# A change to a kernel

A Trainium2 kernel in raw Bass. Each change is traced through the code before it is run; then its result is given, and at the end why.

## The inputs

The reference program's inputs, by name, type and shape:

~~~text
x: float32 [8, 256, 512]
ctx_2048: float32 [8, 256, 512]
L0_attn_Wq: float32 [512, 2048]
L0_attn_Wk: float32 [512, 512]
L0_attn_Wv: float32 [512, 512]
L0_attn_Wo: float32 [2048, 512]
L0_attn_bo: float32 [512]
L0_xattn_ssm_kernel: float32 [32, 512]
L0_xattn_D: float32 [32]
L0_ffn_w_gate_up: float32 [4096, 512]
L0_ffn_w_proj: float32 [512, 2048]
~~~

## The kernel

This version passes the check below. Parts that the changes do not touch are left out, as marked.

~~~python
import itertools
from contextlib import ExitStack
import concourse.bass as bass
import numpy as np
from concourse import mybir
F32 = mybir.dt.float32
F16 = mybir.dt.float16
BF16 = mybir.dt.bfloat16
I32 = mybir.dt.int32
ALU = mybir.AluOpType
ACT = mybir.ActivationFunctionType
AX_X = mybir.AxisListType.X
AX_XY = mybir.AxisListType.XY
ABSMAX = bass.bass_isa.ReduceOp.absmax
P = 128
B, S, D = 8, 256, 512
TT = S // P
DB = D // P
NH, NG, DH = 32, 8, 64
REP = NH // NG
# ... lines 21 to 26 left out
KEY_UNITS = {0: 0, 5: 1}
QUERY_UNITS = {n: g for g, n in enumerate(n for n in range(UNITS) if n not in KEY_UNITS)}
# ... lines 29 to 32 left out
HM, HD = 32, 8
ND = HD // 2
NP = HD * ND + HD // 2
WRAP = HD + ND - 1
LB = D // P
HID = 4 * D
HB = HID // P
GROUP = 64
AHEAD = 4
WQT = (2 * HID * D + D * HID) // (P * 512) // B
# ... lines 43 to 45 left out
ACT_SCALE = 2.0 ** 8
# ... lines 47 to 61 left out
def decoder_layer(nc, x, ctx_pairs, wq, wk, wv, wo, bo, kern, dcoef, w_gu, w_p, rope_cos, rope_sin, key_bias, query_bias,
                  ident, out):
    x2_d = nc.dram_tensor("x2_scratch", (B * S, D), F32).ap()
# ... lines 65 to 75 left out
    with ExitStack() as stack:
        def sem(name):
            return stack.enter_context(nc.semaphore(name))
# ... lines 79 to 81 left out
        bank = stack.enter_context(nc.psum_tensor("bank", [P, 8, 512], F32))
        ident_s = sb("ident_s", [P, P])
        ln_stats = sb("ln_stats", [P, TT, 6])
        ln_mv = sb("ln_mv", [P, TT, 2])
# ... lines 86 to 90 left out
        with ExitStack() as p1:
# ... lines 92 to 126 left out
            dcol = sb1("dcol", [HM, 1])
# ... lines 128 to 132 left out
        with ExitStack() as p2:
            sb2 = sb_in(p2)
            x2r = sb2("x2r", [P, B * TT, D])
            hbuf = sb2("hbuf", [P, 2 * TT, D])
            ln2_var = sb2("ln2_var", [P, B * TT])
            ln2_rstd = sb2("ln2_rstd", [P, B * TT])
            kv = sb2("kv", [P, 2, LB * B, NP])
            cpair = sb2("cpair", [P, AHEAD, LB * B, WRAP])
            toep = sb2("toep", [P, AHEAD, D])
            outT = sb2("outT", [P, LB, B, HM, HD])
            with ExitStack() as p2a:
                sb2a = sb_in(p2a)
                qT = sb2a("qT", [P, LB, B, HM, WRAP])
                prod = sb2a("prod", [P, 2, LB * B, HD * HD])
                guT = sb2a("guT", [P, DB, 2 * HID], BF16)
                pT = sb2a("pT", [P, HB, D], BF16)
            with ExitStack() as p3:
                sb3 = sb_in(p3)
                stage = hbuf[:, TT:, :].rearrange("p a d -> p (a d)").rearrange("p (l s) -> p l s", l=LB)
# ... lines 152 to 159 stand in the diff
                rms = sb3("rms", [P, S // SQ])
# ... lines 161 to 166 stand in the diff
        wo_parts = region_o[:].bitcast(F16).rearrange("p (c v r n) -> p c v r n", v=2, c=O_PIECES, n=D)
        wo_hi = [wo_parts[:, c, 0] for c in range(O_PIECES)]
        wo_lo = [wo_parts[:, c, 1] for c in range(O_PIECES)]
        wo_slots = region_o[:].rearrange("p (c r n) -> p c r n", c=O_PIECES, n=D)
        wo_raw = ([wo_slots[:, c + O_SHIFT] for c in range(O_PIECES - O_SHIFT)]
                  + [wffn[:, 2 * c + 2:2 * c + 4, :] for c in range(O_SHIFT)])
        wk_raw = region_c[:, 0:DB * KV].rearrange("p (k n) -> p k n", k=DB)
        wv_raw = region_c[:, DB * KV:2 * DB * KV].rearrange("p (k n) -> p k n", k=DB)
# ... lines 175 to 177 left out
        bias_rows = slice(2 * HALF, 2 * HALF + BIAS_ROWS)
        biased = slice(0, 2 * HALF + BIAS_ROWS)
        key_bias_s = xres[:, 0, 0:S // 2].bitcast(F16)
        kpad = ctx_lo[0:HM, CB // 2:].rearrange("p c s -> p (c s)").bitcast(F32)[:, 0:P + D]
# ... lines 182 to 188 left out
        I_Q = (1, 2, 4, 5)
        TOP_AT = ((7, 0), (6, 0), (7, 2), (7, 3), (7, 0), (7, 1), (1, 0))
        q_cols = [slice(c * (NH * DH // Q_PIECES), (c + 1) * (NH * DH // Q_PIECES)) for c in range(Q_PIECES)]
        o_rows = [slice(c * (CB // O_PIECES), (c + 1) * (CB // O_PIECES)) for c in range(O_PIECES)]
        k_cols, v_cols = slice(NH * DH, NH * DH + KV), slice(NH * DH + KV, NH * DH + 2 * KV)
# ... lines 194 to 269 left out
        qT_free = sem("qT_free")
        h2_done = sem("h2_done")
        t2_filled = sem("t2_filled")
        qT_done = sem("qT_done")
# ... lines 274 to 279 stand in the diff
        ones_done = sem("ones_done")
        first_staged = sem("first_staged")
        first_mixed = sem("first_mixed")
        staged = sem("staged")
        to_filled = sem("to_filled")
        x3_done = sem("x3_done")
        h3_done = sem("h3_done")
# ... lines 287 to 304 left out
        out_stored = sem("out_stored")
        N_ROPE = 2
        QUANT_STORES = 16 * (1 + WQT - GUT)
        STEPS = NG + 2
# ... lines 309 to 315 stand in the diff
        QUANT_STEPS = 11
        THRESHOLDS, DIGITS = 4, 8
        TURN = 512
        GU_TURNS = 2 * HID // TURN
        TURNS = GU_TURNS + HID // TURN
        SC_BANKS, PV_BANKS, WO_BANKS = (0, 1, 2), (3, 6, 7), (4, 5)
        def unit_bank(n):
            return SC_BANKS[(n + 2) % 3] if n < EARLY else WO_BANKS[(n - EARLY) % 2]
        FIRST_BANKS = (2, 0, 1, 5, 6, 3, 4, 5, 4, 5)
# ... lines 325 to 334 left out
        def wait_apart(eng, signal, value):
            eng.wait_ge(signal, value)
            eng.sem_inc(passed, 1)
        block = stack.enter_context(nc.Block())
        @block.sync
        def _(sp):
# ... lines 341 to 356 left out
            def load_piece(n, dst, src):
                sp.dma_start(dst, src).then_inc(w_in[n], 16)
            sp.dma_start(ident_s[:], ident).then_inc(ident_in, 16)
# ... lines 360 to 425 left out
            def load_head(h, p):
                src = bass.AP(kpad_d.tensor, h * (P + D) + 1, [[1, P], [1, D]])
                sp.dma_start(toep[:, p, :], src).then_inc(toep_in[p], 16)
                sp.dma_start(cpair[:, p], ctx_pairs[h]).then_inc(toep_in[p], 16)
# ... lines 430 to 460 left out
            def load_x2(tiles):
                rows = x2_d[tiles.start * P:tiles.stop * P]
                sp.dma_start(x2r[:, tiles, :], rows.rearrange("(n p) d -> p n d", p=P)).then_inc(x2r_in, 16)
# ... lines 464 to 468 left out
            sp.wait_ge(y_filled, 1)
            for h in range(2, AHEAD):
                load_head(h, h)
            with sp.Fori(0, HM // AHEAD - 1) as n:
                for p in range(AHEAD):
                    sp.wait_ge(y_filled, AHEAD * n + p + 1)
                    load_head(AHEAD * n + p + AHEAD, p)
            with sp.Fori(0, B - 1) as b:
                sp.wait_ge(y_done, TT * (b + 1))
                sp.dma_start(out_t[b], x2r[:, bass.ds(TT * b, TT), :]).then_inc(out_stored, 16)
            for i in range(TT):
                sp.wait_ge(y_done, TT * (B - 1) + i + 1)
                sp.dma_start(out_t[B - 1, :, i, :], x2r[:, TT * (B - 1) + i, :]).then_inc(out_stored, 16)
            sp.wait_ge(out_stored, 16 * (B - 1 + TT))
        @block.tensor
        def _(pe):
            def split_product(dst, pairs, first, last):
                n = len(pairs)
                for k, ((lh, ll), (rh, rl)) in enumerate(pairs):
                    pe.matmul(dst, lh, rh, start=first and k == 0, stop=False)
                    pe.matmul(dst, lh, rl, start=False, stop=False)
                    mm = pe.matmul(dst, ll, rh, start=False, stop=last and k == n - 1)
                return mm
            def turn(b, i, to=0):
                pe.wait_ge(ln_done, TT * b + i + 1)
                for k in range(DB):
                    mm = pe.transpose(bank[:, to + i, k * P:(k + 1) * P], xin[:, i, k * P:(k + 1) * P], ident_s[:])
                mm.then_inc(t_filled, 1)
# ... lines 497 to 499 left out
            def project(b, n, first=False, to=None):
# ... lines 501 to 514 left out
                col = NH * DH + 2 * P * KEY_UNITS[n] if n in KEY_UNITS else 2 * P * QUERY_UNITS[n]
                if to is None:
                    to = FIRST_BANKS[n] if first else unit_bank(n)
                for t in range(2):
                    mm = feature_tile(bank[:, to, t * S:(t + 1) * S], col + t * P)
                mm.then_inc(unit_filled, 1)
            def project_values(b, i, first):
# ... lines 522 to 525 left out
                mm = split_product(bank[:, WO_BANKS[i], :],
# ... lines 527 to 529 left out
                mm.then_inc(v_filled, 1)
            def scores(b, g, first=False):
# ... lines 532 to 548 left out
                both(bank[:, SC_BANKS[2], :], 1, slice(REP * g, REP * (g + 1)), slice(P, S)).then_inc(sc_filled, 1)
            def values(b, g, first):
# ... lines 551 to 558 left out
                for o in range(2):
# ... lines 560 to 563 left out
                    dst = bank[:, pv_bank(g, o), :].rearrange("p (h s) -> p h s", h=2)
                    pe.matmul(dst, v1[:, 0, g, :], sc_first[:, n, o:REP:2, :], start=True, stop=False)
                    mm = pe.matmul(dst[:, :, P:S], v1[:, 1, g, :], sc_second[:, n, o:REP:2, :], start=False, stop=True)
                    mm.then_inc(pv_filled, 1)
            def output(b, g):
                pe.wait_ge(ctx_lo_done, NG * b + g + 1)
                for i in range(TT) if g else reversed(range(TT)):
# ... lines 571 to 573 left out
                    mm = split_product(bank[:, WO_BANKS[i], :],
                                       [((ctx_hi[:, c, cols], ctx_lo[:, c, cols]), (wo_hi[g][:, c - 2 * g, :], wo_lo[g][:, c - 2 * g, :]))
                                        for c in (2 * g, 2 * g + 1)], g == 0, g == NG - 1)
                    if g == NG - 1:
                        mm.then_inc(wo_filled, 1)
# ... lines 579 to 601 left out
            def turn_x2(n):
# ... lines 603 to 605 left out
                for k in range(LB):
                    mm = pe.transpose(bank[:, x2_bank(n), k * P:(k + 1) * P], hbuf[:, n % (2 * TT), k * P:(k + 1) * P], ident_s[:])
                mm.then_inc(t2_filled, 1)
# ... lines 609 to 624 left out
            def top(n):
                where, part = TOP_AT[n]
                square, ones = square_and_ones(n)
# ... lines 628 to 635 left out
                pe.matmul(bank[:, where, part * P:(part + 1) * P], ones, square, start=True, stop=True).then_inc(top_filled, 1)
            def first_batch():
# ... lines 638 to 664 left out
                for step in range(2, STEPS):
# ... lines 666 to 675 left out
                    if 6 <= step < 6 + len(AHEAD_BANKS):
                        project(1, step - 6, to=AHEAD_BANKS[step - 6])
# ... lines 678 to 684 left out
                        pe.wait_ge(unit_turned, UNITS + len(AHEAD_BANKS))
                    for g in range(2 * (n - 3), 2 * (n - 2)):
                        pe.wait_ge(wo_lo_done, g + 1)
                        output(0, g)
            first_batch()
# ... lines 690 to 705 stand in the diff
            for n in range(X2_EARLY, B * TT):
                turn_x2(n)
            pe.wait_ge(qT_free, TT * B)
            pe.wait_ge(wo_undone, TT * B)
            convolve(1, 1)
# ... lines 711 to 729 stand in the diff
                    for k in range(DB):
                        mm = pe.transpose(bank[:, to + i, k * P:(k + 1) * P], hbuf[:, i, k * P:(k + 1) * P], ident_s[:])
                    mm.then_inc(t3_filled, 1)
            def up(b, p, n, guarded):
                if n == 0:
                    pe.wait_ge(h3_lo_done, TT * (b + 1))
                if guarded:
                    pe.wait_ge(hid_done, HB // 2 * b + n - 1)
                for half in range(2):
                    for t in range(2):
# ... lines 740 to 747 stand in the diff
                if not tail:
                    pe.wait_ge(y_done, TT * b)
                for t in range(2):
                    mm = pe.matmul(bank[:, 0 if tail else 4, 0:S], ones[:], sqsum[:, p, t * S:(t + 1) * S], start=(t == 0), stop=(t == 1))
                mm.then_inc(sum_filled, 1)
            def down(b, last=False, tail=False):
                hi, lo, to = (tail_hi, tail_lo, 6) if tail else (hn_hi, hn_lo, 4)
                for c in range(HB):
                    if c == TURN3_AT and not (last or tail):
                        turn_h3(b + 2)
                    if c == TAIL_SUM_AT and last:
# ... lines 759 to 761 left out
                    for i in range(TT) if not tail or c < TAIL_BOTH else ():
                        pe.matmul(bank[:, to + i, :], hi[:, c, i * P:(i + 1) * P], pT[:, c, :], start=(c == 0), stop=False)
                        mm = pe.matmul(bank[:, to + i, :], lo[:, c, i * P:(i + 1) * P], pT[:, c, :], start=False,
                                       stop=(c == HB - 1))
                        if c == HB - 1:
                            mm.then_inc(down_filled, 1)
                for i in range(TT) if tail else ():
                    for c in range(TAIL_BOTH, HB):
                        pe.matmul(bank[:, to + i, :], hi[:, c, i * P:(i + 1) * P], pT[:, c, :], start=False, stop=False)
                        mm = pe.matmul(bank[:, to + i, :], lo[:, c, i * P:(i + 1) * P], pT[:, c, :], start=False,
                                       stop=(c == HB - 1))
                    mm.then_inc(down_filled, 1)
            def ffn(b, p, first=False, last=False):
                for n in range(HB // 2):
                    up(b, p, n, not first or n >= 2)
                    if n == 1 and not first:
                        sum_squares(b - 1, 1 - p)
                    if n == (FIRST_OUT_AT if first else OUT_AT) and not last:
                        turn_out(b + 1)
                    if first and n == FIRST_TURN3_AT:
# ... lines 782 to 791 stand in the diff
            with pe.Fori(1, B // 2 - 1) as i:
                ffn(2 * i, 0)
                ffn(2 * i + 1, 1)
            ffn(B - 2, 0)
            ffn(B - 1, 1, last=True)
            down(B - 1, tail=True)
        @block.scalar
        def _(act):
            def high(b, i, at=0):
                act.wait_ge(t_filled, TT * b + i + 1)
                act.activation(hT_hi[:, :, i * P:(i + 1) * P], bank[:, at + i, :].rearrange("p (k s) -> p k s", k=DB),
                               ACT.Copy, scale=ACT_SCALE).then_inc(hT_hi_done, 1)
            def take_values(b, i):
                act.wait_ge(v_filled, TT * b + i + 1)
                act.activation(v1[:, i, :, 0:DH], bank[:, WO_BANKS[i], :].rearrange("p (g c) -> p g c", g=NG),
# ... lines 807 to 827 left out
            def take_sums(b, g, first):
                for o in range(2):
# ... lines 830 to 832 left out
                    last = act.copy(rsum[o * DH:(o + 1) * DH], bank[DH:P, pv_bank(g, o), :])
                last.then_inc(sums_copied, 1)
# ... lines 835 to 847 left out
            def spread(f, what, dst, step, part):
                rows = slice(part * (WQT // 2), (part + 1) * (WQT // 2))
# ... lines 850 to 886 left out
            def take_x2(n):
# ... lines 888 to 890 left out
                dst = qT[:, :, n // TT, heads, :]
                act.copy(dst[:, :, :, 0:HD], src)
                act.copy(dst[:, :, :, HD:WRAP], src[:, :, :, 0:WRAP - HD]).then_inc(qT_free, 1)
# ... lines 894 to 921 left out
            def sum_rows(n):
# ... lines 923 to 926 left out
                act.activation(square_and_ones(n)[0], ident_s[:], ACT.Copy, scale=wmax[:, n:n + 1]).then_inc(row_squared, 1)
# ... lines 928 to 988 left out
            with act.Fori(1, B - 1) as b:
# ... lines 990 to 992 left out
            for n in range(TURNS):
                act.wait_ge(y_filled, n * (HM // TURNS) + 2)
                if n:
                    act.wait_ge(tern_in, 16 * n)
                if n < GU_TURNS:
                    rows = slice(n * TURN, (n + 1) * TURN)
                    act.dma_start_transpose(guT[:, :, rows], guq_d[rows]).then_inc(tern_in, 16)
                else:
                    cols = slice((n - GU_TURNS) * TURN, (n - GU_TURNS + 1) * TURN)
                    act.dma_start_transpose(pT[:, cols.start // P:cols.stop // P, :], pq_d[:, cols]).then_inc(tern_in, 16)
            def stage_out(b):
                act.copy(stage.rearrange("p l (h r) -> p l h r", r=HD),
                         outT[:, :, bass.ds(b, 1), :, :].rearrange("p l a h r -> p l (a h) r")).then_inc(staged, 1)
# ... lines 1006 to 1012 stand in the diff
                if n >= 2 or not first:
                    act.wait_ge(sqsum_done, HB // 2 * b + n - 1)
                act.activation(square[:, n % 2], hid[:, p, 2 * n:2 * n + 2, :].rearrange("p a s -> p (a s)"),
                               ACT.Square).then_inc(square_done, 1)
            def high_hidden(b, p, q, hi=hn_hi):
# ... lines 1018 to 1029 stand in the diff
                        high_hidden(b - 1, 1 - p, n - 2)
                    if first and n == FIRST_TURN3_AT:
                        high3(b + 1, 1 - p)
                square_of(b, p, HB // 2 - 1, first)
                if not first and not last:
                    high3(b + 1, 1 - p)
            def stage_first(i):
                heads = slice(i * (HM // TT), (i + 1) * (HM // TT))
                act.copy(stage.rearrange("p l (h r) -> p l h r", r=HD)[:, :, heads, :],
# ... lines 1039 to 1048 stand in the diff
                ffn(2 * i, 0)
                ffn(2 * i + 1, 1)
            ffn(B - 2, 0)
            ffn(B - 1, 1, last=True)
            for q in range(4):
                high_hidden(B - 1, 1, q, tail_hi)
        @block.vector
        def _(dve):
            def statistics(src, i, n, mv):
                dve.bn_stats(ln_stats[:, i, :], src).then_inc(ln_step, 1)
                wait_apart(dve, ln_step, 2 * n + 1)
                dve.bn_aggr(mv, ln_stats[:, i, :]).then_inc(ln_step, 1)
            def standardise(dst, src, i, n, done):
                dve.wait_ge(rstd_done, n + 1)
                dve.tensor_scalar(dst, src, ln_mv[:, i, 0:1], ln_rstd[:, i:i + 1], ALU.subtract, ALU.mult).then_inc(done, 1)
            def prepare(b, at):
                dve.wait_ge(xin_in, 16 * (b + 1))
                for i in range(TT):
                    statistics(xin[:, i, :], i, at + i, ln_mv[:, i, :])
            def prepared(b):
                for i in range(TT):
                    standardise(xin[:, i, :], xin[:, i, :], i, b, ln_done)
            def low(b, i, at=0):
                dve.wait_ge(hT_hi_done, TT * b + i + 1)
                dve.scalar_tensor_tensor(hT_lo[:, :, i * P:(i + 1) * P], bank[:, at + i, :].rearrange("p (k s) -> p k s", k=DB),
                                         ACT_SCALE, hT_hi[:, :, i * P:(i + 1) * P], ALU.mult, ALU.subtract
                                         ).then_inc(hT_lo_done, 1)
            def rotate(b, n, first=False, to=None):
                if to is None:
                    to = FIRST_BANKS[n] if first else unit_bank(n)
                src = bank[:, to, :].rearrange("p (a s) -> p a s", a=2)
# ... lines 1080 to 1083 left out
                dve.tensor_tensor(slot[:, 0], src, cos_s[:].unsqueeze(1).to_broadcast([P, 2, S]), ALU.mult)
                dve.tensor_tensor(slot[:, 1], src[:, ::-1, :], sin_s[:], ALU.mult).then_inc(unit_turned, 1)
            def normalise(b, g, first):
# ... lines 1087 to 1100 left out
                for o in range(2):
                    rows = slice(o * DH, (o + 1) * DH)
                    dve.tensor_tensor(ctx32[rows, g % 2].rearrange("p h s -> p (h s)"), bank[0:DH, pv_bank(g, o), :],
                                      rsumT[rows], ALU.mult).then_inc(pv_free, 1)
            def output(b, i, dst=None):
# ... lines 1106 to 1112 left out
                dve.tensor_tensor(xres[:, i, :] if dst is None else dst, xres[:, i, :], scratch, ALU.add).then_inc(x2_ready, 1)
# ... lines 1114 to 1117 left out
            def square(n):
                dve.wait_ge(wmax_done, 1 if n == I_K else 2)
                dve.tensor_scalar(square_and_ones(n)[0], ident_s[:], wmax[:, n:n + 1], None, ALU.mult).then_inc(squared, 1)
            def find_scale(n):
                one = slice(n, n + 1)
# ... lines 1123 to 1125 left out
                dve.tensor_reduce(wtop[:, one], bank[:, where, part * P:(part + 1) * P], AX_X, ALU.max).then_inc(wscale_step, 1)
                dve.wait_ge(wscale_step, step + 1)
                floor = 2.0 ** -50 if n in (I_V, I_O) else W_FLOOR
                if n != I_K:
# ... lines 1130 to 1132 left out
                    dve.tensor_scalar(wpow[:, one], wpow[:, one], ROOT_BIAS, floor, ALU.mult, ALU.max).then_inc(wscale_step, 1)
                else:
# ... lines 1135 to 1137 left out
                    dve.tensor_scalar(wpow[:, one], wpow[:, one], floor, 2.0 ** 100, ALU.max, ALU.min).then_inc(wscale_step, 1)
                dve.wait_ge(wscale_step, step + 3)
                dve.reciprocal(winv[:, one], wpow[:, one]).then_inc(wscale_step, 1)
                dve.wait_ge(wscale_step, step + 4)
                dve.tensor_scalar(wscale[:, one], winv[:, one], W_TOP, None, ALU.mult).then_inc(wscale_step, 1)
            def low_weight(n):
                raw, hi, lo = WEIGHTS[n]
                dve.wait_ge(w_hi_done, n + 1)
                dve.scalar_tensor_tensor(lo, raw, wscale[:, n:n + 1], hi, ALU.mult, ALU.subtract).then_inc(w_lo_done, 1)
            def lay_bias(c):
                by = 1.0 / (QK_DOWN * ACT_SCALE * W_TOP) ** 2
                q, one = slice(I_Q[c], I_Q[c] + 1), slice(c, c + 1)
                dve.wait_ge(wscale_step, SCALE_STEPS * (I_Q[c] + 1))
                dve.tensor_scalar(cap_scale[:, one], wpow[:, I_K:I_K + 1], wpow[:, q], by / (DH ** 0.5 * CAP),
                                  ALU.mult, ALU.mult).then_inc(undo_done, 1)
                dve.tensor_scalar(dist_scale[:, one], winv[:, I_K:I_K + 1], winv[:, q], 1.0 / (by * BIAS_SCALE),
                                  ALU.mult, ALU.mult).then_inc(undo_done, 1)
# ... lines 1155 to 1157 left out
                dve.tensor_scalar(k_low[bias_rows, 2 * c:2 * c + 2], key_bias_s[bias_rows].unsqueeze(1).to_broadcast([BIAS_ROWS, 2, S]),
                                  dist_scale[bias_rows, one], None, ALU.mult).then_inc(bias_done, 1)
# ... lines 1160 to 1174 left out
            def find_thresholds(f):
# ... lines 1176 to 1180 left out
                dve.tensor_scalar(gscale[:], gsum[:], 1.0 / GROUP, 1e-8, ALU.mult, ALU.max).then_inc(quant_step, 1)
                dve.wait_ge(quant_step, base + 2)
                dve.tensor_scalar(gthr[:], gscale[:], 257.0 / 512.0, None, ALU.mult).then_inc(quant_step, 1)
# ... lines 1184 to 1189 left out
            def find_below(f, cut=w_cut):
                base = QUANT_STEPS * f + THRESHOLDS
                dve.wait_ge(quant_step, base + 1)
                dve.tensor_tensor(cut, w_bf[:], cut, ALU.add).then_inc(quant_step, 1)
# ... lines 1194 to 1196 left out
                dve.tensor_tensor(w_ternary, w_ternary, cut, ALU.subtract).then_inc(quant_step, 1)
            def scale_digits(f, part, direct=None):
                base = QUANT_STEPS * f + DIGITS
                dve.wait_ge(quant_step, base + part)
                if direct is not None:
                    digits = w_ternary.rearrange("p t (n c) -> p t n c", c=GROUP)
                    dve.tensor_tensor(digits, digits, direct, ALU.mult).then_inc(quant_step, 1)
                elif part == 0:
                    dve.wait_ge(spread_done, 4 * f + 4)
                    dve.tensor_tensor(w_ternary, w_ternary, w_by, ALU.mult).then_inc(quant_step, 1)
                elif part == 1:
                    dve.tensor_tensor(w_by, w_ternary, w_bf[:], ALU.subtract).then_inc(quant_step, 1)
                else:
                    dve.tensor_tensor(w_ternary, w_bf[:], w_by, ALU.add).then_inc(quant_step, 1)
# ... lines 1211 to 1249 left out
            def standardise_x2(n):
# ... lines 1251 to 1257 left out
                dve.tensor_scalar(hbuf[:, n % (2 * TT), :], x2r[:, n, :], ln2_mv[:, n, 0:1], ln2_rstd[:, n:n + 1],
                                  ALU.subtract, ALU.mult).then_inc(h2_done, 1)
# ... lines 1260 to 1302 left out
            def first_batch():
# ... lines 1304 to 1336 left out
                dve.tensor_tensor(kpad[:, P:P + 1], kpad[:, P:P + 1], dcol[:], ALU.add).then_inc(kpad_step, 1)
# ... lines 1338 to 1342 left out
                for step in range(2, STEPS):
# ... lines 1344 to 1347 left out
                    if step == NG + 1:
                        find_scale(I_O)
                        dve.wait_ge(wscale_step, SCALE_STEPS * I_O + 3)
                        dve.tensor_scalar(undo_o[:], wpow[:, I_V:I_V + 1], wpow[:, I_O:I_O + 1],
                                          1.0 / (ACT_SCALE * W_TOP * W_TOP * V_DOWN), ALU.mult, ALU.mult).then_inc(undo_done, 1)
# ... lines 1353 to 1366 left out
                    if 6 <= step < 6 + len(AHEAD_BANKS):
                        rotate(1, step - 6, to=AHEAD_BANKS[step - 6])
# ... lines 1369 to 1388 left out
            first_batch()
            with dve.Fori(1, B - 1) as b:
                attend(b)
            last_batch()
# ... lines 1393 to 1398 stand in the diff
                mix_ahead(h, p, slice(0, LB * B)).then_inc(y_free, 1)
            def views(h, p, b):
                y = bank[:, 4 * p:4 * p + 4, :].rearrange("p l (b x) -> p (l b) x", b=B)
                q = qT[:, :, :, bass.ds(h, 1), :].rearrange("p l b a r -> p (l b) (a r)")
                return y[:, b], q[:, b], prod[:, p, b]
            def windows(v, offset, by):
# ... lines 1405 to 1411 stand in the diff
                                  same, ALU.mult)
                opposite = windows(y, ND * HD, [[1, ND]])
                dve.tensor_tensor(windows(slots, behind, [[HD + 1, ND]]), opposite, windows(q, ND, [[1, ND]]), ALU.mult)
                dve.tensor_tensor(windows(slots, HD * HD - ND, [[1, ND]]), opposite, windows(q, 0, [[1, ND]]), ALU.mult)
            def mix_ahead(h, p, b):
                y, q, slots = views(h, p, b)
                ahead = [[HD, ND], [1, HD]]
                return dve.tensor_tensor(windows(slots, 0, ahead), windows(y, 0, ahead), windows(q, 0, [[1, ND], [1, HD]]), ALU.mult)
            def gather(h, p, b=slice(0, LB * B), terms=ND):
                if terms == ND:
                    dve.wait_ge(halved, h + 1)
                slots = views(h, p, b)[2]
                out = outT[:, :, :, bass.ds(h, 1), :].rearrange("p l b a r -> p (l b) (a r)")[:, b]
                return dve.tensor_reduce(out, windows(slots, 0, [[1, HD], [HD, terms]]), AX_X, ALU.add)
            mix(0, 0, first=True)
            mix(1, 1, first=True)
            gather(0, 0).then_inc(mix_done, 1)
            with dve.Fori(1, HM // 2 - 1) as hp:
                for p in range(2):
# ... lines 1431 to 1453 stand in the diff
                dve.scalar_tensor_tensor(hid[:, p, 2 * n:2 * n + 2, :].rearrange("p a s -> p (a s)"), bank[:, 2 + n % 2, :],
                                         1.0 / ACT_SCALE, silu[:, n % 2], ALU.mult, ALU.mult).then_inc(hid_done, 1)
            def mean_square(b, at=4):
                dve.wait_ge(sum_filled, b + 1)
                dve.transpose(sumT[:], bank[:, at, 0:S]).then_inc(sum_turned, 1)
                wait_apart(dve, sum_turned, b + 1)
                dve.tensor_scalar(mean[:], sumT[:].rearrange("p (n c) -> p n c", c=SQ)[:, :, 0], 1.0 / (HID * ACT_SCALE ** 2),
                                  RMS_EPS / ACT_SCALE ** 2, ALU.mult, ALU.add).then_inc(mean_done, 1)
# ... lines 1462 to 1464 left out
            def scaled(b, p, q):
# ... lines 1466 to 1469 left out
                dve.tensor_tensor(h, h, rmsT[:].unsqueeze(1).to_broadcast([P, 4, S]), ALU.mult).then_inc(hn_done, 1)
            def low_hidden(b, p, q, hi=hn_hi, lo=hn_lo):
                dve.wait_ge(hn_hi_done, 4 * b + q + 1)
                rows = slice(4 * q, 4 * q + 4)
                dve.tensor_tensor(lo[:, rows, :], hid[:, p, rows, :], hi[:, rows, :], ALU.subtract).then_inc(hn_lo_done, 1)
            def finish(b, at=4):
                for i in range(TT):
                    tok = x2r[:, bass.ds(TT * b + i, 1), :].rearrange("p a d -> p (a d)")
                    dve.wait_ge(down_filled, TT * b + i + 1)
                    dve.scalar_tensor_tensor(tok, bank[:, at + i, :], 1.0 / ACT_SCALE, tok, ALU.mult, ALU.add).then_inc(y_done, 1)
            def ffn(b, p, first=False, last=False):
                for n in range(HB // 2):
                    if first and n == FIRST_OUT_AT + 1:
                        residual(b + 1)
                    if first and n == FIRST_OUT_AT + 2:
                        residual_standardised(b + 1)
                    if first and n == FIRST_TURN3_AT + 1:
                        low3(b + 1, 1 - p)
                    if n == 2 and not first:
                        spread_rms(b - 1)
# ... lines 1490 to 1495 stand in the diff
                        mean_square(b - 1)
                if not first and not last:
                    residual(b + 1)
                    residual_standardised(b + 1)
                    low3(b + 1, 1 - p)
# ... lines 1501 to 1521 stand in the diff
                ffn(2 * i, 0)
                ffn(2 * i + 1, 1)
            ffn(B - 2, 0)
            ffn(B - 1, 1, last=True)
            mean_square(B - 1, at=0)
# ... lines 1527 to 1532 left out
            finish(B - 1, at=6)
        @block.gpsimd
        def _(pool):
            def deviation(n, steps=None, mv=ln_mv, var=ln_var, rstd=ln_rstd, tiles=slice(0, TT)):
                wait_apart(pool, ln_step, 2 * TT * (n + 1) if steps is None else steps)
                v, r = var[:, tiles], rstd[:, tiles]
                pool.tensor_scalar(v, mv[:, tiles, 1], LN_EPS, None, ALU.add).then_inc(var_done, 1)
# ... lines 1540 to 1546 stand in the diff
                pool.tensor_tensor(slot[:, 0], slot[:, 0], slot[:, 1], ALU.add).then_inc(unit_summed, 1)
            def mask(b, g):
                wait_apart(pool, exp_done, NG * b + g + 1)
                for s in (sc_first[:, g % 3, :, 0:P], sc_second[:, g % 3]):
                    last = pool.affine_select(s, s, pattern=[[0, REP], [1, P]],
                                              compare_op=ALU.is_ge, fill=0.0, base=0, channel_multiplier=-1)
                last.then_inc(masked, 1)
            def low_ctx(b, g):
                pool.wait_ge(ctx_hi_done, NG * b + g + 1)
                pool.tensor_tensor(ctx_lo[:, 2 * g:2 * g + 2, :], ctx32[:, g % 2], ctx_hi[:, 2 * g:2 * g + 2, :],
                                   ALU.subtract).then_inc(ctx_lo_done, 1)
            def keep_x2(b, steps):
                wait_apart(pool, ln_step, steps)
                pool.tensor_copy(ln2_mv[:, bass.ds(TT * b, TT), :], x2_mv[:]).then_inc(x2_mv_done, 1)
            def attend(b):
                for step in range(STEPS):
# ... lines 1563 to 1568 left out
                    if step == 7:
                        keep_x2(b - 1, 4 * TT * b + 2 * TT)
                        deviation(b + 1, 4 * TT * b + 4 * TT)
# ... lines 1572 to 1575 left out
            def products(n):
                p = n % 2
                c = cpair[:, n]
                ahead = bass.AP(c.tensor, c.offset, [c.ap[0], [WRAP, LB * B], [1, ND], [1, HD]])
                here = c[:, :, 0:HD].unsqueeze(2).to_broadcast([P, LB * B, ND, HD])
                pool.tensor_tensor(kv[:, p, :, 0:ND * HD].rearrange("p c (n r) -> p c n r", r=HD), here, ahead, ALU.mult)
                pool.tensor_tensor(kv[:, p, :, ND * HD:NP], c[:, :, 0:ND], c[:, :, ND:HD], ALU.mult).then_inc(kv_ready, 1)
            def last_batch():
                b = B - 1
                early, rest = slice(0, X2_EARLY), slice(X2_EARLY, B * TT)
# ... lines 1586 to 1603 left out
            def first_batch():
# ... lines 1605 to 1617 left out
                for step in range(2, STEPS):
# ... lines 1619 to 1629 left out
                    if step == 2:
                        deviation(1, 4 * TT)
# ... lines 1632 to 1638 left out
            with pool.Fori(1, B - 1) as b:
                attend(b)
            last_batch()
            def halve(h, p):
                pool.wait_ge(y_free, h + 1)
                slots = prod[:, p]
                pool.tensor_tensor(slots[:, :, 0:ND * HD], slots[:, :, 0:ND * HD], slots[:, :, ND * HD:], ALU.add
                                   ).then_inc(halved, 1)
            for n in range(2, AHEAD):
                pool.wait_ge(toep_in[n], 32)
                pool.wait_ge(y_filled, n - 1)
                products(n)
                halve(n - 2, n % 2)
            with pool.Fori(1, HM // AHEAD) as q:
                for n in range(AHEAD):
                    pool.wait_ge(toep_in[n], 32 * (q + 1))
                    pool.wait_ge(y_filled, AHEAD * q + n - 1)
                    products(n)
                    halve(AHEAD * q + n - 2, n % 2)
            halve(HM - 2, 0)
            def accumulate(b, p, n):
# ... lines 1660 to 1662 left out
                else:
                    pool.wait_ge(sqsum_done, HB // 2 * b + n)
                    pool.tensor_tensor(sqsum[:, p], sqsum[:, p], square[:, n % 2], ALU.add).then_inc(sqsum_done, 1)
            def inverse_rms(b):
                pool.wait_ge(mean_done, b + 1)
                pool.tensor_tensor(rms[:], mean[:], exponent[:].to_broadcast([P, S // SQ]), ALU.pow).then_inc(rms_done, 1)
            def ffn(b, p, first=False, last=False):
                for n in range(HB // 2):
                    if n == (FIRST_OUT_AT + 1 if first else HB // 2 - 1) and not last:
                        deviation3(b + 1)
# ... lines 1673 to 1680 stand in the diff
                ffn(2 * i, 0)
                ffn(2 * i + 1, 1)
            ffn(B - 2, 0)
            ffn(B - 1, 1, last=True)
            inverse_rms(B - 1)
def shape_constants():
# ... lines 1687 to 1695 left out
    at = np.arange(S, dtype=np.float64) - S // 2
    slopes = np.array(SLOPES, dtype=np.float64)[:, None] * BIAS_SCALE * np.ones(S)
    query_bias = np.stack(pieces(slopes) + pieces(-slopes * at))
    key_bias = np.zeros((BIAS_ROWS, S), dtype=np.float16)
    key_bias[0:BIAS_ROWS // 2] = at
    key_bias[BIAS_ROWS // 2:BIAS_ROWS] = 1.0
    return cos, sin, key_bias, query_bias, np.eye(P, dtype=np.float32)
def kernel(x, ctx_2048, L0_attn_Wq, L0_attn_Wk, L0_attn_Wv, L0_attn_Wo, L0_attn_bo, L0_xattn_ssm_kernel, L0_xattn_D,
# ... lines 1704 to 1708 left out
    c = np.asarray(ctx_2048).reshape(B, HM, HD, LB, P).transpose(1, 4, 3, 0, 2)[:, ::-1]
    c = np.concatenate([c, c[..., 0:WRAP - HD]], axis=-1).reshape(HM, P, LB * B, WRAP)
# ... lines 1711 to 1723 left out
~~~

## The check

Each version is built for the chip and then run in the instruction-level simulator with its race detector on. The run must end, and the outputs must be finite and agree with the reference within bounds. A version can fail by a data race, a semaphore race, a deadlock, NaN or inf, wrong values, a read of memory that it has not written, or a refusal by the build. The simulator fills memory that was never written with NaN and refuses most reads of bytes that still belong to an earlier tile. The race detector takes semaphore waits and drains, with what follows from them, as order. Queue order serves between TensorE's matmuls and transposes, except in the row-tile case below; on another engine it does not order a compute instruction's write after an earlier compute instruction's read, whatever the distance. It also counts as data races, when nothing orders them, two engines on one PSUM bank and 32-partition quadrant, reads included; two matmuls from different row tiles of one tiling mode into one bank and quadrant; and two Pool instructions in which different Q7 cores both read or both write the same 16 partitions, the cores being counted from each operand's start partition. A wait on an engine's compute instruction covers its earlier compute instructions. Most reads of SBUF or PSUM bytes last written under another tensor's name are refused, padding included.

## Change 1, to the kernel above

~~~diff
--- before.py
+++ after.py
@@ -152,8 +152,8 @@
                 hid = sb3("hid", [P, 2, HB, S])
                 hn_hi = sb3("hn_hi", [P, HB, S], F16)
                 silu = sb3("silu", [P, 2, 2 * S])
-                h3_hi = sb3("h3_hi", [P, 2, DB, S], F16)
-                h3_lo = sb3("h3_lo", [P, 2, DB, S], F16)
+                odd_hi = sb3("odd_hi", [P, DB, S], F16)
+                odd_lo = sb3("odd_lo", [P, DB, S], F16)
                 sqsum = sb3("sqsum", [P, 2, 2 * S])
                 sumT = sb3("sumT", [P, S])
                 mean = sb3("mean", [P, S // SQ])
@@ -161,6 +161,9 @@
                 rmsT = sb3("rmsT", [P, S])
                 ones = sb3("ones", [P, P])
                 square = toep[:, 0:2, :]
+                pairs = cpair[:].rearrange("p a c n -> p (a c n)").bitcast(F16)
+                even_hi, even_lo = [pairs[:, v * DB * S:(v + 1) * DB * S].rearrange("p (k s) -> p k s", k=DB) for v in range(2)]
+                h3_hi, h3_lo = (even_hi, odd_hi), (even_lo, odd_lo)
                 tail_hi, tail_lo = [guT[:, k, :].bitcast(F16).rearrange("p (c s) -> p c s", c=HB) for k in range(2)]
                 hn_lo = kv[:].rearrange("p a c n -> p (a c n)").bitcast(F16)[:, 0:HB * S].rearrange("p (c s) -> p c s", c=HB)
         wq_raw = region_o[:].rearrange("p (k n) -> p k n", k=DB)
@@ -274,6 +277,7 @@
         toep_in = [sem(f"toep_in{p}") for p in range(AHEAD)]
         kv_ready = sem("kv_ready")
         y_filled = sem("y_filled")
+        y_first_filled = sem("y_first_filled")
         y_free = sem("y_free")
         halved = sem("halved")
         mix_done = sem("mix_done")
@@ -309,7 +313,7 @@
         WO_AFTER = 5
         WO_SEEN = 4
         OUT_AT, TURN3_AT = HB // 2 - 2, 10
-        FIRST_OUT_AT, FIRST_TURN3_AT = 1, 4
+        FIRST_OUT_AT, FIRST_TURN3_AT = 2, 5
         FIRST_OUT, FIRST_TURN3, OUT = 0, 2, 6
         TAIL_SUM_AT, TAIL_BOTH = 5, 3 * HB // 4
         PLACED_K, PLACED_Q = 16 * 3, 16 * 2
@@ -690,16 +694,18 @@
             with pe.Fori(1, B - 1) as b:
                 attend(b)
             last_batch()
-            def convolve(h, n):
+            def convolve_some(n, batches, rows):
                 p = n % 2
-                pe.wait_ge(kv_ready, h + 1)
-                for l in range(LB):
-                    dst = bank[:, 4 * p + l, :].rearrange("p (b c) -> p b c", c=HD * HD)[:, :, 0:NP]
+                for l in rows:
+                    dst = bank[:, 4 * p + l, :].rearrange("p (b c) -> p b c", c=HD * HD)[:, batches, 0:NP]
                     for m in range(l + 1):
                         d = l - m
-                        mm = pe.matmul(dst, toep[:, n, d * P:(d + 1) * P], kv[:, p, m * B:(m + 1) * B, :],
+                        mm = pe.matmul(dst, toep[:, n, d * P:(d + 1) * P], kv[:, p, m * B + batches.start:m * B + batches.stop, :],
                                        start=(m == 0), stop=(m == l))
-                mm.then_inc(y_filled, 1)
+                return mm
+            def convolve(h, n):
+                pe.wait_ge(kv_ready, h + 1)
+                convolve_some(n, slice(0, B), range(LB)).then_inc(y_filled, 1)
             pe.wait_ge(qT_free, X2_EARLY)
             pe.wait_ge(pv_free, 2 * NG * B)
             convolve(0, 0)
@@ -711,19 +717,21 @@
             for h in range(2, AHEAD):
                 pe.wait_ge(y_free, h - 1)
                 convolve(h, h)
-            with pe.Fori(1, HM // AHEAD) as q:
+            with pe.Fori(1, HM // AHEAD - 1) as q:
                 for n in range(AHEAD):
                     pe.wait_ge(y_free, AHEAD * q + n - 1)
                     convolve(AHEAD * q + n, n)
-            def turn_out(b, to=OUT):
-                if to == OUT:
-                    pe.wait_ge(staged, b + 1)
+            for n in range(AHEAD - 1):
+                pe.wait_ge(y_free, HM - AHEAD + n - 1)
+                convolve(HM - AHEAD + n, n)
+            def turn_out_tile(i, to):
+                for k in range(LB):
+                    mm = pe.transpose(bank[:, to + i, k * P:(k + 1) * P], stage[:, k, i * P:(i + 1) * P], ident_s[:])
+                mm.then_inc(to_filled, 1)
+            def turn_out(b):
+                pe.wait_ge(staged, b + 1)
                 for i in range(TT):
-                    if to == FIRST_OUT:
-                        pe.wait_ge((first_staged, staged)[i], 1)
-                    for k in range(LB):
-                        mm = pe.transpose(bank[:, to + i, k * P:(k + 1) * P], stage[:, k, i * P:(i + 1) * P], ident_s[:])
-                    mm.then_inc(to_filled, 1)
+                    turn_out_tile(i, OUT)
             def turn_h3(b, to=OUT):
                 for i in range(TT):
                     pe.wait_ge(h3_done, TT * b + i + 1)
@@ -740,8 +748,8 @@
                         dst = bank[:, 2 * half + n % 2, t * S:(t + 1) * S]
                         col = half * HID + (2 * n + t) * P
                         for k in range(DB):
-                            pe.matmul(dst, guT[:, k, col:col + P], h3_hi[:, p, k, :], start=(k == 0), stop=False)
-                            mm = pe.matmul(dst, guT[:, k, col:col + P], h3_lo[:, p, k, :], start=False, stop=(k == DB - 1))
+                            pe.matmul(dst, guT[:, k, col:col + P], h3_hi[p][:, k, :], start=(k == 0), stop=False)
+                            mm = pe.matmul(dst, guT[:, k, col:col + P], h3_lo[p][:, k, :], start=False, stop=(k == DB - 1))
                 mm.then_inc(up_filled, 1)
             def sum_squares(b, p, tail=False):
                 pe.wait_ge(sqsum_done, HB // 2 * (b + 1))
@@ -782,10 +790,18 @@
                         turn_h3(b + 1)
                 if not first:
                     down(b - 1, last)
+            pe.wait_ge(y_free, HM - 2)
+            pe.wait_ge(kv_ready, HM)
+            convolve_some(AHEAD - 1, slice(0, 1), range(LB)).then_inc(y_first_filled, 1)
+            pe.wait_ge(y_free, HM - 1)
+            pe.wait_ge(first_staged, 1)
+            turn_out_tile(0, FIRST_OUT)
+            convolve_some(AHEAD - 1, slice(1, B), (3, 2))
+            pe.wait_ge(staged, 1)
+            turn_out_tile(1, FIRST_OUT)
+            convolve_some(AHEAD - 1, slice(1, B), (1, 0)).then_inc(y_filled, 1)
+            turn_h3(0, FIRST_TURN3)
             pe.wait_ge(tern_in, 16 * TURNS)
-            pe.wait_ge(y_free, HM - 1)
-            turn_out(0, FIRST_OUT)
-            turn_h3(0, FIRST_TURN3)
             ffn(0, 0, first=True)
             pe.wait_ge(ones_done, 1)
             ffn(1, 1)
@@ -1006,7 +1022,7 @@
             def high3(b, p, at=OUT):
                 for i in range(TT):
                     act.wait_ge(t3_filled, TT * b + i + 1)
-                    act.activation(h3_hi[:, p, :, i * P:(i + 1) * P], bank[:, at + i, :].rearrange("p (k s) -> p k s", k=DB),
+                    act.activation(h3_hi[p][:, :, i * P:(i + 1) * P], bank[:, at + i, :].rearrange("p (k s) -> p k s", k=DB),
                                    ACT.Copy, scale=ACT_SCALE).then_inc(h3_hi_done, 1)
             def square_of(b, p, n, first):
                 act.wait_ge(hid_done, HB // 2 * b + n + 1)
@@ -1018,12 +1034,15 @@
                 act.wait_ge(hn_done, 4 * b + q + 1)
                 act.copy(hi[:, 4 * q:4 * q + 4, :], hid[:, p, 4 * q:4 * q + 4, :]).then_inc(hn_hi_done, 1)
             def ffn(b, p, first=False, last=False):
-                if not last:
+                if not (first or last):
                     act.wait_ge(to_filled, TT * (b + 1))
                     stage_out(b + 1)
                 for n in range(HB // 2):
                     act.wait_ge(up_filled, HB // 2 * b + n + 1)
                     act.activation(silu[:, n % 2], bank[:, n % 2, :], ACT.Silu, scale=1.0 / ACT_SCALE).then_inc(silu_done, 1)
+                    if first and n == FIRST_OUT_AT - 1:
+                        act.wait_ge(mix_done, HM + 1)
+                        stage_out(b + 1)
                     if n:
                         square_of(b, p, n - 1, first)
                     if not first and 2 <= n < 6:
@@ -1039,10 +1058,10 @@
                          outT[:, :, 0, heads, :]).then_inc((first_staged, staged)[i], 1)
             act.wait_ge(mix_done, HM // TT + 1)
             stage_first(0)
-            act.wait_ge(first_mixed, 2)
+            act.wait_ge(first_mixed, 3)
             stage_first(1)
             high3(0, 0, FIRST_TURN3)
-            act.wait_ge(mix_done, HM + 1)
+            act.wait_ge(y_free, HM)
             ffn(0, 0, first=True)
             ffn(1, 1)
             with act.Fori(1, B // 2 - 1) as i:
@@ -1393,6 +1412,7 @@
             dve.wait_ge(qT_free, TT * B)
             dve.sem_inc(mix_done, 1)
             def mix(h, p, first=False):
+                dve.wait_ge(y_filled, h + 1)
                 mix_behind(h, p, slice(0, LB * B))
                 if not first:
                     dve.wait_ge(mix_done, h)
@@ -1405,7 +1425,6 @@
                 return bass.AP(v.tensor, v.offset + offset, [*v.ap[0:-1], *by])
             def mix_behind(h, p, b):
                 y, q, slots = views(h, p, b)
-                dve.wait_ge(y_filled, h + 1)
                 behind = ND * HD
                 same = windows(q, 0, [[0, ND - 1], [1, HD]])
                 dve.tensor_tensor(windows(slots, behind + 1, [[HD + 1, ND - 1], [1, HD]]), windows(y, HD, [[HD, ND - 1], [1, HD]]),
@@ -1431,23 +1450,24 @@
                     mix(2 * hp + p, p)
                     gather(2 * hp + p - 1, 1 - p).then_inc(mix_done, 1)
             mix(HM - 2, 0)
-            gather(HM - 3, 1).then_inc(mix_done, 1)
-            def residual(b, at=OUT):
+            def residual_tile(b, i, at=OUT):
+                tok = x2r[:, bass.ds(TT * b + i, 1), :].rearrange("p a d -> p (a d)")
+                dve.wait_ge(to_filled, TT * b + i + 1)
+                dve.tensor_tensor(tok, bank[:, at + i, :], tok, ALU.add).then_inc(x3_done, 1)
+                wait_apart(dve, x3_done, TT * b + i + 1)
+                statistics(tok, i, 2 * B * TT + TT * b + i, ln_mv[:, i, :])
+            def residual(b):
                 for i in range(TT):
-                    tok = x2r[:, bass.ds(TT * b + i, 1), :].rearrange("p a d -> p (a d)")
-                    dve.wait_ge(to_filled, TT * b + i + 1)
-                    dve.tensor_tensor(tok, bank[:, at + i, :], tok, ALU.add).then_inc(x3_done, 1)
-                    wait_apart(dve, x3_done, TT * b + i + 1)
-                    statistics(tok, i, 2 * B * TT + TT * b + i, ln_mv[:, i, :])
+                    residual_tile(b, i)
             def residual_standardised(b):
                 for i in range(TT):
                     tok = x2r[:, bass.ds(TT * b + i, 1), :].rearrange("p a d -> p (a d)")
-                    standardise(hbuf[:, i, :], tok, i, B + 2 + b, h3_done)
+                    standardise(hbuf[:, i, :], tok, i, B + 3 + b, h3_done)
             def low3(b, p, at=OUT):
                 for i in range(TT):
                     dve.wait_ge(h3_hi_done, TT * b + i + 1)
-                    dve.scalar_tensor_tensor(h3_lo[:, p, :, i * P:(i + 1) * P], bank[:, at + i, :].rearrange("p (k s) -> p k s", k=DB),
-                                             ACT_SCALE, h3_hi[:, p, :, i * P:(i + 1) * P], ALU.mult, ALU.subtract
+                    dve.scalar_tensor_tensor(h3_lo[p][:, :, i * P:(i + 1) * P], bank[:, at + i, :].rearrange("p (k s) -> p k s", k=DB),
+                                             ACT_SCALE, h3_hi[p][:, :, i * P:(i + 1) * P], ALU.mult, ALU.subtract
                                              ).then_inc(h3_lo_done, 1)
             def gated(b, p, n):
                 dve.wait_ge(silu_done, HB // 2 * b + n + 1)
@@ -1490,6 +1510,11 @@
                     if not first and 2 <= n < 6:
                         scaled(b - 1, 1 - p, n - 2)
                     gated(b, p, n)
+                    if first and n == 0:
+                        gather(HM - 2, 0, others)
+                        gather(HM - 1, 1, others).then_inc(mix_done, 2)
+                        dve.wait_ge(mix_done, HM + 1)
+                        dve.memset(ones[:], 1.0).then_inc(ones_done, 1)
                     if not first and 2 <= n < 6:
                         low_hidden(b - 1, 1 - p, n - 2)
                     if n == 1 and not first:
@@ -1501,21 +1526,24 @@
                 if not (first or last):
                     finish(b - 1)
             one, others = slice(0, LB * B, B), slice(1, LB * B)
+            gather(HM - 3, 1, one).then_inc(first_mixed, 1)
+            dve.wait_ge(y_first_filled, 1)
             mix_behind(HM - 1, 1, one)
+            dve.wait_ge(first_mixed, 1)
+            mix_ahead(HM - 1, 1, one).then_inc(first_mixed, 1)
+            dve.wait_ge(first_mixed, 2)
+            gather(HM - 1, 1, one, terms=HD)
+            residual_tile(0, 0, FIRST_OUT)
+            gather(HM - 2, 0, one).then_inc(first_mixed, 1)
+            residual_tile(0, 1, FIRST_OUT)
+            for i in range(TT):
+                standardise(hbuf[:, i, :], x2r[:, i, :], i, B + 2 + i, h3_done)
+            low3(0, 0, FIRST_TURN3)
+            gather(HM - 3, 1, others).then_inc(mix_done, 1)
+            dve.wait_ge(y_filled, HM)
+            mix_behind(HM - 1, 1, others)
             dve.wait_ge(mix_done, HM - 1)
-            mix_ahead(HM - 1, 1, one).then_inc(first_mixed, 1)
-            dve.wait_ge(first_mixed, 1)
-            gather(HM - 1, 1, one, terms=HD)
-            gather(HM - 2, 0, one).then_inc(first_mixed, 1)
-            residual(0, FIRST_OUT)
-            gather(HM - 2, 0, others).then_inc(mix_done, 1)
-            residual_standardised(0)
-            mix_behind(HM - 1, 1, others)
-            low3(0, 0, FIRST_TURN3)
             mix_ahead(HM - 1, 1, others).then_inc(y_free, 1)
-            gather(HM - 1, 1, others).then_inc(mix_done, 1)
-            dve.wait_ge(mix_done, HM + 1)
-            dve.memset(ones[:], 1.0).then_inc(ones_done, 1)
             ffn(0, 0, first=True)
             ffn(1, 1)
             with dve.Fori(1, B // 2 - 1) as i:
@@ -1540,7 +1568,9 @@
                 pool.wait_ge(var_done, n + 1)
                 pool.tensor_tensor(r, v, exponent[:].to_broadcast([P, tiles.stop - tiles.start]), ALU.pow).then_inc(rstd_done, 1)
             def deviation3(b):
-                deviation(B + 2 + b, 2 * TT * (2 * B + b + 1))
+                deviation(B + 3 + b, 2 * TT * (2 * B + b + 1))
+            def deviation_of_tile(i):
+                deviation(B + 2 + i, 2 * (2 * B * TT + i + 1), tiles=slice(i, i + 1))
             def add_parts(b, n):
                 slot = parts[:, n % RING]
                 pool.wait_ge(unit_turned, UNITS * b + n + 1)
@@ -1673,8 +1703,10 @@
                     accumulate(b, p, n)
                     if n == 0 and not first:
                         inverse_rms(b - 1)
-            deviation3(0)
+            for i in range(TT):
+                deviation_of_tile(i)
             halve(HM - 1, 1)
+            pool.wait_ge(mix_done, HM + 1)
             ffn(0, 0, first=True)
             ffn(1, 1)
             with pool.Fori(1, B // 2 - 1) as i:
~~~

### Trace

1. Hunks in order.
- h3_hi/h3_lo split: `odd_*` are own tensors, `even_*` lie on `cpair` as F16.
- New semaphore `y_first_filled`; `FIRST_OUT_AT, FIRST_TURN3_AT` become 2, 5.
- PE: `convolve_some(n, batches, rows)`. The loop ends at head 27, then heads 28 to 30 are unrolled, and head 31 is done in three parts (batch 0; batches 1..7 rows 3,2; batches 1..7 rows 1,0) mixed with `turn_out_tile`. `turn_h3(0)` now precedes the `tern_in` wait.
- ACT: `high3` indexing; `stage_out(1)` moved inside ffn at n == 1 behind `mix_done` 33; `first_mixed` 3; wait on `y_free` HM.
- DVE: the `y_filled` wait moves from `mix_behind` to `mix`; `residual_tile`; new ordering of gathers and mixes for heads 29 to 31; the `ones` memset moves into ffn n == 0.
- Pool: one deviation per tile, numbering shifted by one, and a wait on `mix_done` HM + 1.

2. Space and operands of `even_*`. `cpair` is 4*32*11 = 1408 fp32 per partition, hence 2816 F16; `v * DB * S` reaches 2048. It fits. The last reader of cpair is Pool's `products` for head 31, which increments `kv_ready` to 32. PE passes `pe.wait_ge(kv_ready, HM)` before `turn_h3(0, FIRST_TURN3)`, and ACT writes even_hi only after `t3_filled`. That chain closes the overwrite. All accesses stay under the tensor cpair.

3. Head 31's input: kv slot 1, toep slot 3. `kv_ready` 32 is waited for. Banks 4..7 were last read by mix(29,1), whose `mix_ahead` makes `y_free` 30; PE waits `y_free` >= HM - 2 = 30. The first part (batch 0, all four rows) is therefore ordered after those reads.

4. PE counts. Heads 0..30 give `y_filled` 31, and the last part gives 32. SP waits for at most 28, ACT's transposes for at most 11*2 + 2 = 24, Pool's products for at most 30. None depends on the split head.

5. Batch 0 columns under the later start flags. For batches 1..7, `start=(m == 0)` clears the bank's written bits, not its data, as the Trainium skill's PSUM page states; batch 0's sums are complete and stay readable. No value is lost.

6. Can DVE be reading batch 0 while PE writes batches 1..7 of the same banks? DVE:
`gather(HM - 3, 1, one).then_inc(first_mixed, 1)`
`dve.wait_ge(y_first_filled, 1)`
`mix_behind(HM - 1, 1, one)`
`mix_ahead(HM - 1, 1, one).then_inc(first_mixed, 1)`.
With `one = slice(0, LB * B, B)` on `"p l (b x) -> p (l b) x"`, indices 0, 8, 16, 24 are picked: batch 0 of l = 0, 1, 2, 3, hence banks 4, 5, 6, 7.

7. PE after the first part:
`pe.wait_ge(y_free, HM - 1)`
`pe.wait_ge(first_staged, 1)`
`turn_out_tile(0, FIRST_OUT)`
`convolve_some(AHEAD - 1, slice(1, B), (3, 2))`.
Row 3 writes bank 4*1 + 3 = 7, row 2 bank 6, on all 128 partitions. What orders these after the reads of step 6?
- `y_free` 31 comes from mix(30,0), which DVE issues before those reads.
- `first_staged` comes from ACT's `stage_first(0)`, which waits only for `mix_done` HM // TT + 1 = 17, reached after gather(15). `mix_done` is 1 plus the gathers, so this lies many heads earlier.
- `turn_out_tile(0)` has no wait of its own.
No wait on `first_mixed` or on a later DVE increment stands there. In the other direction, DVE's reads wait for `y_first_filled`, which precedes rows (3, 2). Its next wait on PE, `to_filled` 1, comes after the reads and covers PE's work only through the tile-0 transposes, which precede rows (3, 2). The pair is unordered both ways.

8. Rows (1, 0), by contrast, follow `pe.wait_ge(staged, 1)`. ACT gives that after `first_mixed` 3, which DVE increments after `mix_ahead(..., one)`. Banks 5 and 4 are safe, and only banks 7 and 6 are exposed. The columns are disjoint, but the PSUM page holds that TensorE write against VectorE read on one bank and quadrant collides at any address.

9. Does the chain hang before that? PE tile 0 needs `first_staged`, which is free of DVE's tail. DVE's `residual_tile(0, 0)` needs `to_filled` 1, then gather(30, one) makes `first_mixed` 3. ACT stages, PE does tile 1, `to_filled` is 2. Pool's `halve(30, 0)` needs `y_free` 31, already given. No cycle.

10. Prod slot 1. `mix_behind(31, one)` writes from ND*HD up, while gather(29, one) reads the lower 32. Pool's halve(29) read the upper half before `halved` 30, awaited inside the gather. `mix_ahead` writes the lower half behind `first_mixed` 1. For the others, `mix_done` HM - 1 = 31 counts 1 + gathers 0..29. Closed.

11. Statistics counts. Tile i: n = 32 + i, so `ln_step` ends at 2*(33 + i), matching `2 * (2 * B * TT + i + 1)`. Deviation indices are B+2, B+3, then B+3+b for b >= 1; standardise uses the same. Batch 1 expects 2*2*18 = 72 and n = 35 ends at 72. These agree.

12. ffn(0). `gather(HM - 1, 1, others).then_inc(mix_done, 2)` brings 31 to 33 = HM + 1. ACT's `stage_out(1)` at n == 1, before PE's `turn_out(1)` after up n == 2, needs nothing later: PE's up(2) requires `hid_done` 1, from gated(0), so it progresses. Banks 6, 7 are then free, since gated(0) is after DVE's last mix.

13. Forecast: the deciding fault is step 7. PE's writes of banks 7 and 6 for batches 1..7 and DVE's batch-0 reads of those banks have no order on any schedule, so a detector working from waits should report it in the first run through this tail. Nothing found in the printed lines fails earlier: no build refusal, no cycle, no miscount. A data race on PSUM banks is expected.

Verdict before the run: it fails with a data race (chance of passing: 5 in 100).

### Result

The version failed with a data race.

~~~text
PsumBankConflict: PSUM bank conflict (core 0): PE WRITE(bank) and the earlier DVE READ(bank) both use PSUM bank 7, partitions 0-31, and nothing orders them: the earlier instruction is DVE instruction #1021 and engine PE is only synchronized with DVE instructions through #1017.
Prior Instruction I-6882 : DVE TensorTensor out=[dt.float32@prod_set+2108:[[4096, 128], [512, 4], [1, 4]]] in=[dt.float32@bank_set+2080:[[4096, 128], [512, 4], [1, 4]], dt.float32@qT_set+341:[[11264, 128], [2816, 4], [1, 4]]] op=AluOpType.mult 
Current Instruction I-2509 :  PE Matmult out=[dt.float32@bank_set+3648:[[4096, 128], [64, 7], [1, 36]]] in=[dt.float32@kv_set+1188:[[2304, 128], [1, 252]], dt.float32@toep_set+1920:[[2048, 128], [1, 128]]] start_tensor_calc=True stop_tensor_calc=False tile_size=(128, 128) tile_position=(0, 0) 
~~~

## Trying a fix

Step 7. Bank offset 3648 = 7*512 + 64 is row 3, batch 1; DVE #1021 is the last multiply of `mix_behind(HM - 1, 1, one)`, with qT offset 341 = 31*11. `first_mixed` 2 follows `mix_ahead` as well, so PE waits for it before rows (3, 2).

~~~diff
--- before.py
+++ after.py
@@ -797,4 +797,5 @@
             pe.wait_ge(first_staged, 1)
             turn_out_tile(0, FIRST_OUT)
+            pe.wait_ge(first_mixed, 2)
             convolve_some(AHEAD - 1, slice(1, B), (3, 2))
             pe.wait_ge(staged, 1)
~~~

`first_mixed` 2 comes with DVE's last read of banks 4 to 7 through `one`, so the later PE writes are ordered after these reads. DVE reaches it needing only `y_first_filled`, already given, so no cycle arises. Its third increment follows DVE's own wait for 2, so the new wait does not race with it. The main risk is a second fault in the reordered tail that the bank conflict hid; recounting the overlays and semaphore totals shows none. Chance of passing: 88 in 100.

The patched version passed the check.

The run confirms that the wait removes the conflict and that no second fault stood behind it in the simulator; the patched version was not run on a chip. It cures the fault and gives up the overlap of rows 3 and 2, batches 1 to 7, with DVE's batch-0 products. The "needing only `y_first_filled`" written before this run is false: `gather(HM - 3, 1, one)` also waits for `halved` 30 from Pool. Pool's `halve(HM - 3, 1)` gives that and needs nothing that PE does after the new wait, so there is still no cycle. Before `turn_out_tile(0, FIRST_OUT)` the wait would serve too, holding back that tile.

## Why change 1 failed

The deciding rule is in the check's statement and on the Trainium skill's PSUM page: two engines conflict by bank and 32-partition quadrant, whatever the columns. Before the change `convolve` computed head 31 whole, and DVE waited for its `y_filled` before any read of it, so no such pair existed. On a chip the page gives `PSUM_COLLISION`, status 1004 and wrong read data when the accesses overlap. How often they would overlap here was not run.

The trace in hindsight. The forecast was right. Step 7 decided it, with the right bank, reads and missing wait; step 6 supplied the banks, and step 8 correctly cleared banks 5 and 4. Step 2 holds a false figure: "`v * DB * S` reaches 2048". With v at most 1, DB 4 and S 256 it reaches 1024; the slice end `(v + 1) * DB * S` is 2048, so the fit within 2816 stands. The limits in step 4 and the statistics counts in step 11 recompute. The patched version, with only the wait added, settles the doubts on cycles, statistics numbering and slot reuse as far as the simulator checks them.

To carry over. When a matmul group is split so that another engine reads some columns while TensorE writes the rest, check for each bank and quadrant that waits order every write either before the reads or after the last of them. Disjoint columns in one bank and quadrant still conflict, and a count raised for an earlier head does not cover the new reads.
